# A change to a kernel

A Trainium2 kernel in raw Bass. Each change is traced through the code before it is run; then its result is given, and at the end why.

## The inputs

From the reference program:

~~~python
kernel_name = 'mk_flamingo_gated_d4_seqx_r4_ddd3a8'
~~~

The reference program's inputs, by name, type and shape:

~~~text
x: float32 [4, 512, 256]
ctx_512: float32 [4, 64, 128]
g_xattn: float32 [4]
g_ffn: float32 [4]
L0_xattn_Wk: float32 [256, 256]
L0_xattn_bk: float32 [256]
L0_xattn_Wq: float32 [256, 256]
L0_xattn_bq: float32 [256]
L0_xattn_Wv: float32 [256, 256]
L0_xattn_bv: float32 [256]
L0_xattn_Wck: float32 [128, 256]
L0_xattn_bck: float32 [256]
L0_xattn_Wcq: float32 [256, 256]
L0_xattn_bcq: float32 [256]
L0_xattn_Wcv: float32 [128, 256]
L0_xattn_bcv: float32 [256]
L0_xattn_Wp: float32 [256, 256]
L0_xattn_bp: float32 [256]
L0_ffn_W_fc: float32 [1024, 256]
L0_ffn_b_fc: float32 [1024]
L0_ffn_A_fc: float32 [16, 256]
L0_ffn_B_fc: float32 [1024, 16]
L0_ffn_W_proj: float32 [256, 1024]
L0_ffn_b_proj: float32 [256]
L0_ffn_A_proj: float32 [16, 1024]
L0_ffn_B_proj: float32 [256, 16]
L1_xattn_Wq: float32 [256, 256]
L1_xattn_Wkv: float32 [512, 128]
L1_xattn_Wo: float32 [256, 256]
L1_ffn_W_in: float32 [256, 1024]
L1_ffn_b_in: float32 [1024]
L1_ffn_W_out: float32 [1024, 256]
L1_ffn_b_out: float32 [256]
L2_xattn_Wq: float32 [256, 256]
L2_xattn_bq: float32 [256]
L2_xattn_Wk: float32 [128, 256]
L2_xattn_bk: float32 [256]
L2_xattn_Wv: float32 [128, 256]
L2_xattn_bv: float32 [256]
L2_ffn_w_g: float32 [256, 8]
L2_ffn_c_fc: float32 [8, 256, 1024]
L2_ffn_c_proj: float32 [8, 1024, 256]
L3_xattn_ln1_g: float32 [256]
L3_xattn_ln1_b: float32 [256]
L3_xattn_ln2_g: float32 [256]
L3_xattn_ln2_b: float32 [256]
L3_xattn_a1_wq: float32 [16, 256, 32]
L3_xattn_a1_wk: float32 [16, 256, 32]
L3_xattn_a1_wv: float32 [16, 256, 32]
L3_xattn_a1_li1_w: float32 [512, 256]
L3_xattn_a1_li1_b: float32 [256]
L3_xattn_a1_lnx_g: float32 [256]
L3_xattn_a1_lnx_b: float32 [256]
L3_xattn_a1_lny_g: float32 [256]
L3_xattn_a1_lny_b: float32 [256]
L3_xattn_a1_ln3_g: float32 [256]
L3_xattn_a1_ln3_b: float32 [256]
L3_xattn_a1_li2_w: float32 [256, 1024]
L3_xattn_a1_li2_b: float32 [1024]
L3_xattn_a1_li3_w: float32 [1024, 256]
L3_xattn_a1_li3_b: float32 [256]
L3_xattn_a2_wq: float32 [16, 256, 32]
L3_xattn_a2_wk: float32 [16, 128, 32]
L3_xattn_a2_wv: float32 [16, 128, 32]
L3_xattn_a2_li1_w: float32 [512, 256]
L3_xattn_a2_li1_b: float32 [256]
L3_xattn_a2_lnx_g: float32 [256]
L3_xattn_a2_lnx_b: float32 [256]
L3_xattn_a2_lny_g: float32 [128]
L3_xattn_a2_lny_b: float32 [128]
L3_xattn_a2_ln3_g: float32 [256]
L3_xattn_a2_ln3_b: float32 [256]
L3_xattn_a2_li2_w: float32 [256, 1024]
L3_xattn_a2_li2_b: float32 [1024]
L3_xattn_a2_li3_w: float32 [1024, 256]
L3_xattn_a2_li3_b: float32 [256]
L3_ffn_gate_w: float32 [16, 256]
L3_ffn_gate_bias: float32 [16]
L3_ffn_gate_proj: float32 [16, 352, 256]
L3_ffn_up_proj: float32 [16, 352, 256]
L3_ffn_down_proj: float32 [16, 256, 352]
L3_ffn_shared_gate_w: float32 [704, 256]
L3_ffn_shared_up_w: float32 [704, 256]
L3_ffn_shared_down_w: float32 [256, 704]
~~~

## The kernel

This version passes the check below. Parts that the changes do not touch are left out, as marked.

~~~python
import concourse.bass as bass
from concourse import mybir
from contextlib import ExitStack
F32 = mybir.dt.float32
U32 = mybir.dt.uint32
BF16 = mybir.dt.bfloat16
ALU = mybir.AluOpType
ACT = mybir.ActivationFunctionType
AX, AXY = mybir.AxisListType.X, mybir.AxisListType.XY
RMAX = bass.bass_isa.ReduceOp.max
P = 128
B, T, C = 4, 512, 256
QT = T // P
NT = B * QT
KC = C // P
TC, CC = 64, 128
H = 16
FF = 4 * C
FC = FF // P
D0, D3 = 16, 32
SLOT = 32
G = H * SLOT // P
# ... lines 23 to 25 left out
E3, I3 = 16, 352
NX3 = E3 + 2
IC3 = [128, 128, 96]
EPS = 1e-5
# ... lines 30 to 37 stand in the diff
    "w2a": dict(wq=2 * 256, wk=256, wv=256, bq=2, bk=2, wg=2 * E2),
    "w3a": dict(wq=2 * 512, wk=2 * 512, wv=2 * 512, li1=4 * 256, li2=2 * FF, li3=FC * 256,
                xg=2, xb=2, yg=2, yb=2, g3=2, b3=2, bh=FC),
    "w3b": dict(wq=2 * 512, wk=512, wv=512, li1=4 * 256, li2=2 * FF, li3=FC * 256,
                xg=2, xb=2, yg=1, yb=1, g3=2, b3=2, bh=FC),
    "w3g": dict(gw=2 * E3),
}
ROWS = ["b0v", "b0cv", "b0p", "b0proj", "b1out", "b2v", "ln1g", "ln1b", "ln2g", "ln2b",
# ... lines 46 to 54 left out
def width(pack):
    return sum(PACKS[pack].values())
def program(nc, x_in, ctxT_in, ctx_in, gates_in, packs_in, lora_in, rows_in, e2_in, e3_in,
            slots2, yslots2, slots3, yslots3, out):
    ctx = ExitStack()
    with ctx:
        def sems(stage, names):
# ... lines 62 to 68 stand in the diff
                   ("xn", QT * C), ("xT", KC * T), ("yT", KC * T), ("Pr", 2 * 1024), ("PT", 2 * 1024),
                   ("kv", 10368), ("wa", width("w0a") + width("w0f") + width("w1a")), ("wf", 2 * 2048 + FC)]
        for name, n in regions:
            LAY[name] = (at, n)
            at += n
        arena = ctx.enter_context(nc.sbuf_tensor("arena", [P, at], F32))
        slot_of3 = ctx.enter_context(nc.sbuf_tensor("slot_of3", [P, TOPK3 * NT], U32))
        weight_row3 = ctx.enter_context(nc.sbuf_tensor("weight_row3", [P, NB3], U32))
        batch_row3 = ctx.enter_context(nc.sbuf_tensor("batch_row3", [P, 3], U32))
        batch_u = ctx.enter_context(nc.sbuf_tensor("batch_u", [P, NB3], U32))
        lane_u = ctx.enter_context(nc.sbuf_tensor("lane_u", [P, 1], U32))
        row_of2 = ctx.enter_context(nc.sbuf_tensor("row_of2", [P, 2 * NT], U32))
        spare_u = ctx.enter_context(nc.sbuf_tensor("spare_u", [P, 2 * NT], U32))
        slot_of2 = ctx.enter_context(nc.sbuf_tensor("slot_of2", [P, 2 * NT], U32))
        ident16 = ctx.enter_context(nc.sbuf_tensor("ident16", [P, P], BF16))
        causal16 = ctx.enter_context(nc.sbuf_tensor("causal16", [P, P], BF16))
        zeros = ctx.enter_context(nc.sbuf_tensor("zeros", [P, C], F32))
        def region(name, off=0, n=None):
            a, size = LAY[name]
            n = size - off if n is None else n
            assert off + n <= at - a
            return arena[:, a + off:a + off + n]
        def view(name, pattern, start=0, cols=None, **k):
            return region(name, start, cols).rearrange(pattern, **k)
        PS = ctx.enter_context(nc.psum_tensor("PS", [P, 8, 512], F32))
# ... lines 94 to 96 left out
        ident = region("ident")
        ones = region("ones")
# ... lines 99 to 101 left out
        xT = view("xT", "p (k n) -> p k n", k=KC)
# ... lines 103 to 105 left out
        qT = view("qT", "p (k n) -> p k n", n=T)
        kT = view("kT", "p (k n) -> p k n", n=T)
# ... lines 108 to 111 left out
        row = {n: region("rows", i * C, C) for i, n in enumerate(ROWS)}
# ... lines 113 to 130 left out
        def kv_views(name, off, d):
            nch = H * d // P
# ... lines 133 to 145 left out
        def scratch(n):
            so[0] += n
            assert so[0] <= LAY["small"][1], so[0]
            return small[:, so[0] - n:so[0]]
        stats = scratch(QT * 6)
        mv = scratch(QT * 2)
        rstd = scratch(QT)
        varp = scratch(QT)
        nmax = scratch(64)
        rsum = scratch(64)
        rrec = scratch(64)
# ... lines 157 to 163 stand in the diff
        aw = scratch(3 * 16)
# ... lines 165 to 171 stand in the diff
        J_D, J_E, J_F, J_G, J_H = 12, 16, 20, 24, 40
        class Chain:
            def __init__(self, eng, sem, base=0, it=None, per=0):
                self.eng, self.sem, self.base, self.it, self.per, self.n = eng, sem, base, it, per, 0
# ... lines 176 to 183 left out
            def link(self, ins):
                self.wait(self.mark(ins))
            def close(self):
                assert self.it is None or self.n == self.per, f"{self.sem}: {self.n} steps, {self.per} said"
            def after(self, iterations=1):
                return self.base + self.n * iterations
        def dve_stats(src, tiles):
            nc.vector.memset(carrier, 0.0)
            for t in tiles:
                last = nc.vector.bn_stats(stats[:, 6 * t:6 * t + 6], src(t))
            return last
        def dve_norm(ch, it, src, dst, n=QT, first=0):
# ... lines 196 to 198 left out
            for t in range(n):
                last = v.bn_aggr(mv[:, 2 * t:2 * t + 2], stats[:, 6 * t:6 * t + 6])
# ... lines 201 to 203 left out
            for t in range(n):
                last = v.tensor_scalar(dst(t), src(t), mv[:, 2 * t:2 * t + 1], rstd[:, t:t + 1],
# ... lines 206 to 210 left out
        def pe_to_features(src, nchunk, bank0):
            last = []
# ... lines 213 to 224 left out
        def pe_context(pe, s, kv, wk, wv, kT_src, vdup, ready):
# ... lines 226 to 229 left out
            for b in range(B):
                nc.tensor.matmul(PS[:, 4 + b, 0:H * kv["d"]], vdup(b), wv, start=True, stop=True).then_inc(s["kv_psum"], 1)
        def dve_context(v, s, kv, inmask, bk, bv, tmp, ch):
            hc = P // kv["d"]
            for c in range(kv["nch"]):
# ... lines 235 to 240 left out
                for b in range(B):
                    nc.vector.tensor_tensor(
                        kv["k"][:, c, b, :].rearrange("p (h n) -> p h n", h=hc),
                        src[:, b * TC:(b + 1) * TC].unsqueeze(1).to_broadcast([P, hc, TC]),
                        inmask.unsqueeze(2).to_broadcast([P, hc, TC]), ALU.mult).then_inc(s["kv_ready"], 1)
            for b in range(B):
                v.wait_ge(s["kv_psum"], kv["nch"] + b + 1)
# ... lines 248 to 254 left out
                for j in range(2):
                    nc.vector.tensor_scalar(
                        vb[:, :, j, 0:kv["d"]],
                        src.rearrange("p (r j e) -> p r j e", j=2, e=kv["d"])[:, :, j, :],
                        half[:, j:j + 1], None, ALU.mult).then_inc(s["kv_ready"], 1)
# ... lines 260 to 262 left out
        half = region("in64")
# ... lines 264 to 268 left out
        def widths(t, causal):
            return (list(range(t + 1)), (t + 1) * P) if causal else (list(range(t, QT)), T)
        def span(kt, causal):
            return (kt * P, T) if causal else (0, (kt + 1) * P)
        def turned(kt, causal):
            lo, hi = span(kt, causal)
            n = (hi - lo) // P
            return BYLEN[n].rearrange("p (h q) -> p h q", h=4)
        def per_chunk(cfg):
# ... lines 278 to 286 stand in the diff
        def ring_of(cfg):
            ring, at_step = [], []
            for g, t in STEPS:
                mine = []
                for i, kt in enumerate(widths(t, cfg["causal"])[0]):
                    masked = not cfg["causal"] and kt == t
                    mine.append((len(ring), "d" if masked or i % 2 == 0 else "a", kt))
# ... lines 294 to 301 left out
        def upto(e, ring, r):
# ... lines 303 to 320 left out
        def pe_self(pe, s, it, j, cfg):
# ... lines 322 to 333 left out
                        ins = nc.tensor.matmul(PS[:, 6 + i % 2, 0:nv], cfg["xkv"][:, k, c * P:(c + 1) * P],
                                               cfg["wv"][:, k * nv:(k + 1) * nv], start=k == 0, stop=k == KC - 1)
# ... lines 336 to 343 left out
            def free_bank(r):
                if r >= 3:
                    if ring[r - 3] == "a":
                        pe.wait_ge(s["pT_act"], tally(cfg, it, "pT_act", upto("a", ring, r - 3)))
                    else:
                        pe.wait_ge(s["pT_dve"], tally(cfg, it, "pT_dve", upto("d", ring, r - 3)))
            for n in range(len(STEPS) + 1):
# ... lines 351 to 362 stand in the diff
                    if cfg["causal"]:
                        for hh in range(4):
                            nc.tensor.matmul(PS[:, hh, t * P:w], ident16[:, :], causal16[:, :], start=False, stop=True
                                             ).then_inc(s["scores"], 1)
                if n >= 1:
# ... lines 368 to 377 left out
                    if t == QT - 1:
                        last = mine[-1][0]
                        pe.wait_ge(s["pT_act"], tally(cfg, it, "pT_act", upto("a", ring, last)))
                        pe.wait_ge(s["pT_dve"], tally(cfg, it, "pT_dve", upto("d", ring, last)))
                        c, p = chunk_of(cfg, g)
                        if p == 0 and c >= 1:
                            pe.wait_ge(s["raw"], tally(cfg, it, "raw", c))
                        order = range(QT) if cfg["causal"] else range(QT - 1, -1, -1)
# ... lines 386 to 392 stand in the diff
                        ins.then_inc(s["av"], 1)
                        r, c = out_
                        free_bank(r)
                        pe.wait_ge(s["rrec"], tally(cfg, it, "rrec", c + 1))
                        for t in range(QT):
                            ins = nc.tensor.transpose(PS[:, 4 + r % 3, t * P:(t + 1) * P],
                                                      cfg["shares"][:, t * P:(t + 1) * P], ident)
                        ins.then_inc(s["pT_psum"], 1)
        def turn_copy(cfg, r, kt, t):
            lo, _ = span(kt, cfg["causal"])
            return (turned(kt, cfg["causal"])[:, :, t * P - lo:(t + 1) * P - lo],
                    PS[:, 4 + r % 3, :].rearrange("p (h q) -> p h q", h=4))
        def act_self(act, s, it, j, cfg):
# ... lines 406 to 413 left out
            def exp(n, hh):
                g, t = STEPS[n]
                w = widths(t, cfg["causal"])[1]
                m = n * 4 + hh
# ... lines 418 to 424 stand in the diff
                t = STEPS[n][1]
                mine = [x for x in at_step[n][0] if x[1] == "a"]
                for r, _, kt in mine[first:first + count]:
                    act.wait_ge(s["pT_psum"], tally(cfg, it, "pT_psum", r + 1))
                    to, of = turn_copy(cfg, r, kt, t)
                    nc.scalar.activation(to, of, ACT.Copy).then_inc(s["pT_act"], 1)
            for n in range(len(STEPS) + 1):
                for half in range(2):
# ... lines 433 to 437 left out
                if n >= 1 and at_step[n - 1][1] is not None:
                    c = at_step[n - 1][1][1]
                    act.wait_ge(s["av"], tally(cfg, it, "av", c + 1))
                    nc.scalar.activation(qT[:, c, :], PS[:, 7, :], ACT.Copy).then_inc(s["raw"], 1)
        def dve_self(v, s, it, j, cfg):
# ... lines 443 to 456 left out
            def turn(n, first, count):
                t = STEPS[n][1]
                mine = [x for x in at_step[n][0] if x[1] == "d"]
                for r, _, kt in mine[first:first + count]:
                    v.wait_ge(s["pT_psum"], tally(cfg, it, "pT_psum", r + 1))
                    to, of = turn_copy(cfg, r, kt, t)
                    if not cfg["causal"] and kt == t:
                        ins = nc.vector.tensor_tensor(to, of, region("later").unsqueeze(1).to_broadcast([P, 4, P]),
                                                      ALU.mult)
# ... lines 466 to 494 left out
        def pe_cross(pe, s, it, j, b, cfg):
# ... lines 496 to 498 left out
            for c in range(kv["nch"]):
                if c >= 2:
                    pe.wait_ge(s["q"], it * 4 + (c - 1) * (4 // kv["nch"]))
                for k in range(KC):
                    ins = nc.tensor.matmul(PS[:, 6 + c % 2, :], cfg["wq"][:, k * H * kv["d"] + c * P:k * H * kv["d"] + (c + 1) * P],
                                           xT[:, k, :], start=k == 0, stop=k == KC - 1)
                ins.then_inc(s["q_psum"], 4 // kv["nch"])
            pe.wait_ge(s["q"], it * 4 + 4)
            def scores(t):
                if t >= 2:
                    pe.wait_ge(s["shifted"], it * QT + t - 1)
                per = (P // kv["d"]) * TC
                for c in range(kv["nch"]):
                    bank, col = divmod(c * per, 512)
# ... lines 513 to 519 left out
            for t in range(QT):
# ... lines 521 to 533 left out
                for r in range(H // 2):
                    col = (r % 4) * 2 * (kv["d"] + 1)
# ... lines 536 to 540 left out
        def act_cross(act, s, it, j, b, cfg):
# ... lines 542 to 544 left out
            def exp(t):
                act.wait_ge(s["shifted"], it * QT + t + 1)
# ... lines 547 to 556 left out
        def dve_cross(v, s, it, j, b, cfg, ch):
# ... lines 558 to 561 left out
            for c in range(kv["nch"]):
                v.wait_ge(s["q_psum"], it * 4 + (c + 1) * (4 // kv["nch"]))
                if cfg["bq"] is not None:
                    nc.vector.tensor_scalar(cfg["q"][:, c, :], PS[:, 6 + c % 2, :], cfg["bq"][:, c:c + 1], cfg["scale"],
                                            ALU.add, ALU.mult).then_inc(s["q"], 4 // kv["nch"])
                else:
                    nc.vector.tensor_scalar(cfg["q"][:, c, :], PS[:, 6 + c % 2, :], cfg["scale"], None, ALU.mult
                                            ).then_inc(s["q"], 4 // kv["nch"])
            def shift(t):
# ... lines 571 to 576 left out
                nc.vector.tensor_tensor(
                    region("Pr", (t % 2) * 1024, 1024).rearrange("p (a h n) -> p a h n", a=2, n=TC), sc,
                    mx.rearrange("p (a h) -> p a h", a=2).unsqueeze(3).to_broadcast([P, 2, H // 2, TC]), ALU.subtract
                    ).then_inc(s["shifted"], 1)
# ... lines 581 to 593 left out
        def pe_turn_y(pe, s, it, cfg, y_wait):
            nch = cfg["nch"]
            y_wait()
            for c in range(nch):
                if c >= 2:
                    pe.wait_ge(s[("yT_even", "yT_odd")[c % 2]], it * 2 + (c // 2) * (4 // nch))
# ... lines 600 to 602 left out
                ins.then_inc(s["yT_psum"], 4 // nch)
            pe.wait_ge(s["yT_even"], it * 2 + 2)
            pe.wait_ge(s["yT_odd"], it * 2 + 2)
        def pe_out(s, cfg):
            nch = cfg["nch"]
# ... lines 608 to 613 left out
        def act_yT(act, s, it, cfg):
            for c in range(0, cfg["nch"], 2):
                act.wait_ge(s["yT_psum"], it * 4 + (c + 1) * (4 // cfg["nch"]))
                nc.scalar.activation(qT[:, c, :], PS[:, 6, :], ACT.Copy).then_inc(s["yT_even"], 4 // cfg["nch"])
        def dve_yT(v, s, it, cfg):
            for c in range(1, cfg["nch"], 2):
                v.wait_ge(s["yT_psum"], it * 4 + (c + 1) * (4 // cfg["nch"]))
                nc.vector.tensor_copy(qT[:, c, :], PS[:, 7, :]).then_inc(s["yT_odd"], 4 // cfg["nch"])
# ... lines 622 to 626 left out
        def dve_residual(v, s, it, b, bank0, gate, bias, ch, src=None):
# ... lines 628 to 657 left out
        def act_ffn(act, s, it, j, cfg):
            act.wait_ge(xf["xT_psum"], XT(j))
            cfg["copy_x_act"]()
            for f in range(FC):
                act.wait_ge(s["h_psum"], it * FC + f + 1)
                nc.scalar.activation(hT[:, f, :], PS[:, f % 4, :], ACT.Gelu, bias=cfg["b1"][:, f:f + 1]).then_inc(s["h"], 1)
# ... lines 664 to 684 left out
        def plain_copy_act():
            nc.scalar.activation(xT[:, 0, :], PS[:, 6, :], ACT.Copy).then_inc(xf["xT_act"], 1)
        def plain_copy_dve():
            nc.vector.tensor_copy(xT[:, 1, :], PS[:, 7, :]).then_inc(xf["xT_dve"], 1)
        def XT(j):
            return j * KC + KC
        def scaled_copies(g, bb, g2=None, b2=None):
            def a():
                ins = nc.scalar.activation(xT[:, 0, :], PS[:, 6, :], ACT.Identity, bias=bb[:, 0:1], scale=g[:, 0:1])
                if g2 is not None:
                    ins = nc.scalar.activation(xT2[:, 0, :], PS[:, 6, :], ACT.Identity, bias=b2[:, 0:1],
                                               scale=g2[:, 0:1])
                ins.then_inc(xf["xT_act"], 1)
            def d():
                ins = nc.vector.tensor_scalar(xT[:, 1, :], PS[:, 7, :], g[:, 1:2], bb[:, 1:2], ALU.mult, ALU.add)
                if g2 is not None:
                    ins = nc.vector.tensor_scalar(xT2[:, 1, :], PS[:, 7, :], g2[:, 1:2], b2[:, 1:2],
                                                  ALU.mult, ALU.add)
# ... lines 703 to 736 stand in the diff
        c0o = dict(nch=2, y=y0, wo=w0["wp"])
        c0f = dict(w1=w0f["wfc"], w2=w0f["wproj"], b1=w0f["bfc"],
                  copy_x_act=plain_copy_act, copy_x_dve=plain_copy_dve)
        c1c = dict(kv=kv1, norm=True, wq=w1["wq"], bq=None, scale=D0 ** -0.5, y=y0, q=qT,
                  copy_x_act=plain_copy_act, copy_x_dve=plain_copy_dve)
        c1o = dict(nch=2, y=y0, wo=w1["wo"])
        s0k, s1k = sems("kv0", "kv_psum kv_ready"), sems("kv1", "kv_psum kv_ready")
        ss, sc_, so_, sf = (sems("self", SELF_SEMS), sems("cross", CROSS_SEMS), sems("outproj", OUT_SEMS),
                            sems("ffn", FFN_SEMS))
        sq = sems("quant", "lora_psum folded amax all w1scale w1")
        gate_ready = sems("gate", "ready")["ready"]
        dve_step = sems("dve", "step")["step"]
        done = sems("done", "stages")["stages"]
        STAGE = {n: i + 1 for i, n in enumerate("l01 l1ffn l2a route2 l2moe l3a route3".split())}
        sd = sems("l1ffn", "win_psum win_act win_dve amax amax_all scale xq_act xq h_psum h hq_act hq out_psum "
# ... lines 752 to 758 left out
        def pe_l1ffn(pe):
# ... lines 760 to 771 left out
            with pe.Fori(0, B) as b:
                pe.wait_ge(s["xq"], b + 1)
# ... lines 774 to 834 left out
        def dve_l1ffn(v, base):
            s = sd
            v.memset(scratch(1), 0.0).then_inc(s["h"], 4)
# ... lines 838 to 852 left out
            with v.Fori(0, B) as b:
# ... lines 854 to 857 left out
                nc.vector.tensor_scalar(x, x, -32768.0, ax[:, 10:11], ALU.max, ALU.mult).then_inc(s["xq"], 1)
# ... lines 859 to 889 left out
            v.memset(scratch(1), 0.0).then_inc(done, 1)
            return ch.after()
        s2 = sems("l2a", "kv_psum kv q_psum q vb scores shifted probs pT_psum pT heads")
# ... lines 893 to 896 left out
        p2, pT2 = region("Pr", 0, QT * TC), region("PT", 0, QT * TC)
        def pe_l2a(pe):
            s = s2
            pe.wait_ge(ld["w2a"], 16)
            pe.wait_ge(done, STAGE["l1ffn"])
            for c in range(KC):
                nc.tensor.matmul(PS[:, c, 0:B * TC], w2["wk"][:, c * P:(c + 1) * P], ctxT, start=True, stop=True
                                 ).then_inc(s["kv_psum"], 1)
            for b in range(B):
                nc.tensor.matmul(PS[:, 4 + b, 0:C], ctxdup[:, b].rearrange("p j n -> p (j n)"), w2["wv"],
                                 start=True, stop=True).then_inc(s["kv_psum"], 1)
# ... lines 908 to 912 left out
                        ins = nc.tensor.matmul(PS[:, 6 + c, :], w2["wq"][:, k * C + c * P:k * C + (c + 1) * P],
                                               xT[:, k, :], start=k == 0, stop=k == KC - 1)
# ... lines 915 to 932 left out
        def act_l2a(act):
            s = s2
            with act.Fori(0, B) as b:
                act.wait_ge(xf["xT_psum"], XT(b + J_E))
                plain_copy_act()
                act.wait_ge(s["shifted"], b + 1)
                nc.scalar.activation(p2, p2, ACT.Exp).then_inc(s["probs"], 1)
                act.wait_ge(s["pT_psum"], b + 1)
                nc.scalar.activation(pT2, PS[:, 1, 0:2 * P], ACT.Copy).then_inc(s["pT"], 1)
        def dve_l2a(v, base):
# ... lines 943 to 945 left out
                nc.vector.tensor_scalar(k2T[:, c, :], PS[:, c, 0:B * TC], w2["bk"][:, c:c + 1], None, ALU.add
                                        ).then_inc(s["kv"], 1)
# ... lines 948 to 955 left out
            def batch_row(b, ch, last=False):
# ... lines 957 to 961 left out
                    nc.vector.tensor_scalar(qT[:, c, :], PS[:, 6 + c, :], w2["bq"][:, c:c + 1], None, ALU.add
                                            ).then_inc(s["q"], 1)
# ... lines 964 to 966 left out
                nc.vector.tensor_tensor(p2.rearrange("p (t n) -> p t n", t=QT), sc,
                                        nmax[:, 0:QT].unsqueeze(2).to_broadcast([P, QT, TC]), ALU.subtract
                                        ).then_inc(s["shifted"], 1)
# ... lines 970 to 988 left out
            v.memset(scratch(1), 0.0).then_inc(done, 1)
# ... lines 990 to 1056 left out
        def dve_rank(ch, val, rank, e, n=NT):
# ... lines 1058 to 1077 left out
        def dve_route2(v, base):
# ... lines 1079 to 1085 left out
            masks = temp(2 * NT * E2)
# ... lines 1087 to 1108 left out
            step, cur = 1, 0
            while step < nseg:
# ... lines 1111 to 1113 left out
                step, cur = 2 * step, 1 - cur
# ... lines 1115 to 1121 left out
            spare = temp(nseg)
# ... lines 1123 to 1134 left out
            V.tensor_copy(slot_of2[:, :], slot).then_inc(s["slots"], 1)
            ch.link(V.tensor_scalar(spare, slot, float(S2), None, ALU.min))
            V.tensor_copy(row_of2[:, :], spare).then_inc(s["slots"], 1)
# ... lines 1138 to 1144 left out
        def dve_route3(v, base):
# ... lines 1146 to 1178 left out
            wk = wcomb[:, 0:TOPK3 * NT].rearrange("p (k t) -> p k t", k=TOPK3)
# ... lines 1180 to 1190 left out
            step, cur = 1, 0
            while step < NT:
# ... lines 1193 to 1195 left out
                step, cur = 2 * step, 1 - cur
# ... lines 1197 to 1200 left out
            slots = ST3 * P
# ... lines 1202 to 1207 left out
            step, cur = 1, 0
            while step < E3:
# ... lines 1210 to 1212 left out
                step, cur = 2 * step, 1 - cur
# ... lines 1214 to 1221 left out
            V.tensor_copy(slot_of3[:, :], slot).then_inc(s["slots"], 1)
# ... lines 1223 to 1231 left out
            V.tensor_copy(weight_row3[:, :], row_).then_inc(s["slots"], 1)
# ... lines 1233 to 1271 left out
        def sp_moe2(sp):
# ... lines 1273 to 1278 left out
            def rows(e):
# ... lines 1280 to 1383 left out
        def pool_scatter2(pool):
# ... lines 1385 to 1388 left out
            for k in range(2):
                for t in range(NT):
                    at_ = bass.IndirectOffsetOnAxis(ap=slot_of2[:, k * NT + t:k * NT + t + 1], axis=0)
                    nc.gpsimd.indirect_dma_start(out=slots2, out_offset=at_, in_=XN[:, t, :], in_offset=None
                                                 ).then_inc(s["scattered"], 16)
        def pool_moe2(pool):
# ... lines 1395 to 1403 left out
            for q in range(2):
                for k in range(2):
                    for t in range(q * NT // 2, (q + 1) * NT // 2):
                        at_ = bass.IndirectOffsetOnAxis(ap=row_of2[:, k * NT + t:k * NT + t + 1], axis=0)
# ... lines 1408 to 1467 left out
        def sp_moe3(sp):
            s = s3m
            def rows(j, i):
# ... lines 1471 to 1478 left out
        def pe_moe3(pe):
# ... lines 1480 to 1488 left out
            def batch(jj, i, last=False):
                j = jj * 3 + i
                pe.wait_ge(s[f"w{i}"], jj * 16 + 16)
                pe.wait_ge(s["xT"], j + 1)
# ... lines 1493 to 1526 left out
        def dve_moe3(v):
            s = s3m
            def rows_copy(j, i):
                v.wait_ge(s["xT_psum"], j + 1)
                nc.vector.tensor_copy(xsT3[i].rearrange("p k n -> p (k n)"), PS[:, 6, :]).then_inc(s["xT"], 1)
# ... lines 1532 to 1565 left out
        carrier3 = scratch(1)
        def pool_moe3(pool):
            s = s3m
            def weights(j, i):
# ... lines 1570 to 1572 left out
                at_ = bass.IndirectOffsetOnAxis(ap=batch_row3[:, i:i + 1], axis=0)
                nc.gpsimd.indirect_dma_start(out=wbuf3[i], out_offset=None, in_=e3_in.rearrange("e p n -> (e p) n"),
                                             in_offset=at_).then_inc(s[f"w{i}"], 16)
# ... lines 1576 to 1579 left out
            pool.wait_ge(s["slots"], 2)
            for i in range(3):
                weights(i, i)
            pool.wait_ge(ld["zeroed"], 48)
            pool.wait_ge(xf["xn_ready"], J_H + B)
            for k in range(TOPK3):
                for t in range(NT):
                    at_ = bass.IndirectOffsetOnAxis(ap=slot_of3[:, k * NT + t:k * NT + t + 1], axis=0)
# ... lines 1588 to 1597 left out
            for q in range(B):
                for k in range(TOPK3):
                    for t in range(q * QT, (q + 1) * QT):
                        at_ = bass.IndirectOffsetOnAxis(ap=slot_of3[:, k * NT + t:k * NT + t + 1], axis=0)
                        nc.gpsimd.indirect_dma_start(out=yk3[:, k, t, :], out_offset=None, in_=yslots3, in_offset=at_
                                                     ).then_inc(s[f"gathered{q}"], 16)
        s3k = sems("kv3", "tok xT_psum xT kv_psum kv_ready")
        ca, cd = scaled_copies(w3["xg"], w3["xb"], w3["yg"], w3["yb"])
        c3s = dict(after=c0s, nq=4, nch=4, d=D3, causal=False, wq=w3["wq"], wk=w3["wk"], wv=w3["wv"], xq=xT, xkv=xT2,
                   evac=dict(q="d", k="a", v="d"), dve_q=q3_on_dve, act_k=k3_on_act, dve_v=v3_on_dve,
                   values=value3, shares=region("xT", 0, T), copy_x_act=ca, copy_x_dve=cd)
# ... lines 1609 to 1619 left out
        def pe_context3(pe):
            pe.wait_ge(ld["w3b"], 16)
# ... lines 1622 to 1625 left out
            pe_context(pe, s3k, kv3, w3b["wk"], w3b["wv"], ctx3.rearrange("p (b j n) -> p b j n", b=B, j=2)[:, :, 0, :],
                       lambda b: ctx3[:, b * P:(b + 1) * P], lambda: pe.wait_ge(s3k["xT"], 1))
            pe.wait_ge(s3k["kv_ready"], kv_count(kv3))
        def dve_context3(v, base):
            ch = Chain(v, dve_step, base)
            v.wait_ge(ld["ctx3"], 16)
            dve_norm(ch, N_CTX, lambda t: ctok[:, t, :], lambda t: xn[:, t, 0:CC]).then_inc(s3k["tok"], 1)
            v.wait_ge(s3k["xT_psum"], 1)
            v.wait_ge(ld["w3b"], 16)
            nc.vector.tensor_scalar(ctx3, PS[:, 0, :], w3b["yg"][:, 0:1], w3b["yb"][:, 0:1], ALU.mult, ALU.add
                                    ).then_inc(s3k["xT"], 1)
# ... lines 1637 to 1652 left out
        def dve_l3a(v, base):
            of = lambda z: (lambda t: z[:, t, :])
            def first_norms(b, ch):
# ... lines 1656 to 1659 left out
                dve_norm(ch, nb + 1, of(x1), of(xn)).then_inc(xf["xn_ready"], 1)
            def batch_row(b, ch, last=False):
# ... lines 1662 to 1664 left out
                dve_norm(ch, nb + 2, of(xo), of(xn), first=2).then_inc(xf["xn_ready"], 1)
# ... lines 1666 to 1669 left out
                dve_norm(ch, nb + 4, of(x1), of(xn)).then_inc(xf["xn_ready"], 1)
# ... lines 1671 to 1673 left out
                dve_norm(ch, nb + 5, of(xo), of(xn), first=2).then_inc(xf["xn_ready"], 1)
# ... lines 1675 to 1692 left out
            v.memset(scratch(1), 0.0).then_inc(done, 1)
# ... lines 1694 to 1697 left out
        def _(sp):
            sp.dma_start(X, x_in.rearrange("(t p) c -> p t c", p=P)).then_inc(ld["x"], 16)
            sp.dma_start(region("ctx"), ctxT_in).then_inc(ld["ctx"], 16)
            sp.dma_start(region("rows"), rows_in.rearrange("a n -> (a n)").partition_broadcast(P)).then_inc(ld["small"], 16)
            sp.dma_start(region("gates"), gates_in.rearrange("a n -> (a n)").partition_broadcast(P)).then_inc(ld["small"], 16)
            sp.dma_start(lora, lora_in).then_inc(ld["small"], 16)
            n = width("w0a")
            sp.dma_start(region("wa", 0, n), packs_in["w0a"]).then_inc(ld["w0a"], 16)
            sp.dma_start(region("wa", n + width("w0f"), width("w1a")), packs_in["w1a"]).then_inc(ld["w1a"], 16)
            sp.dma_start(region("wa", n, width("w0f")), packs_in["w0f"]).then_inc(ld["w0f"], 16)
            sp.dma_start(region("wf", 0, width("w1f")), packs_in["w1f"]).then_inc(ld["w1f"], 16)
            sp.wait_ge(cst["ready"], 1)
            sp.dma_start(slots2[0:S2, :].rearrange("(t p) c -> p t c", p=P),
                         zeros[:, :].unsqueeze(1).to_broadcast([P, S2 // P, C])).then_inc(ld["zeroed"], 16)
            sp.dma_start(yslots2[S2:S2 + P, :], zeros[:, :]).then_inc(ld["zeroed"], 16)
            sp.dma_start(slots3.rearrange("(t p) c -> p t c", p=P),
                         zeros[:, :].unsqueeze(1).to_broadcast([P, NB3 * ST3, C])).then_inc(ld["zeroed"], 16)
            sp.wait_ge(done, STAGE["l1ffn"])
            sp.dma_start(region("kv", 0, width("w2a")), packs_in["w2a"]).then_inc(ld["w2a"], 16)
            off = W3_OFF
            for name in ("w3a", "w3b", "w3g"):
                sp.dma_start(region("kv", off, width(name)), packs_in[name]).then_inc(ld[name], 16)
# ... lines 1720 to 1722 left out
            sp.dma_start(ctok, ctx_in.rearrange("p (b c) -> p b c", b=B)).then_inc(ld["ctx3"], 16)
# ... lines 1724 to 1726 left out
            for q in range(B):
                sp.wait_ge(s3m["acc"], 4 + 2 * NT + (q + 1) * TOPK3)
                sp.dma_start(out[q * T:(q + 1) * T, :].rearrange("(t p) c -> p t c", p=P), X[:, q * QT:(q + 1) * QT, :]
                             ).then_inc(ld["stored"], 16)
            sp.wait_ge(ld["stored"], B * 16)
        @block.gpsimd
        def _(pool):
            g = nc.gpsimd
            n = [0]
            def link(ins):
                n[0] += 1
                ins.then_inc(cst["step"], 1)
                pool.wait_ge(cst["step"], n[0])
            def select(out, pattern, op, fill, base, mult):
                return g.affine_select(out=out, in_=out, compare_op=op, fill=fill, base=base, pattern=pattern,
                                       channel_multiplier=mult)
            g.memset(ident, 0.0)
# ... lines 1744 to 1749 stand in the diff
            g.iota(lane_u[:, :], pattern=[[0, 1]], base=0, channel_multiplier=1)
            g.iota(spare_u[:, :], pattern=[[P, 2 * NT]], base=S2, channel_multiplier=1)
            for name in ("ones", "later", "upto", "in16", "in32", "in64", "lower"):
                last = g.memset(region(name), 1.0)
            link(last)
            link(select(ident, [[-1, P]], ALU.not_equal, 1.0, 0, 1))
            link(select(region("causal"), [[-1, P]], ALU.is_ge, NEG, 0, 1))
            link(select(region("later"), [[-1, P]], ALU.is_gt, 0.0, 0, 1))
            link(select(region("upto"), [[1, P]], ALU.is_ge, 0.0, 0, -1))
            for name, w in (("in16", 16), ("in32", 32), ("in64", 64)):
                link(select(region(name), [[-w, P // w]], ALU.is_ge, 0.0, 0, 1))
# ... lines 1761 to 1768 stand in the diff
            def quantise_w1():
                pool.wait_ge(sq["w1scale"], 1)
                for i, w in enumerate((w1f["winT"], w1f["wout"])):
                    w = w.rearrange("p (f c) -> p f c", f=FC)
                    inv, sc = (aw[:, o + 8 * i:o + 8 * i + 8].unsqueeze(2).to_broadcast([P, FC, C]) for o in (16, 32))
# ... lines 1774 to 1789 left out
                    pool_norm(pool, b * 6 + (N_G + i))
            pool_logits(pool, logits3())
            pool_moe3(pool)
        @block.tensor
# ... lines 1794 to 1799 stand in the diff
            def w1_here():
                pe.wait_ge(ld["w1a"], 16)
                pe.wait_ge(s0k["kv_ready"], kv_count(kv0))
            pe_context(pe, s1k, kv1, w1["wk"], w1["wv"], ctxT, lambda b: ctxdup[:, b].rearrange("p j n -> p (j n)"), w1_here)
# ... lines 1804 to 1809 stand in the diff
                pe_cross(pe, sc_, b * 2, None, b, c0c)
                pe_turn_y(pe, so_, b * 2, c0o, lambda: pe.wait_ge(sc_["y"], b * 2 * QT + QT))
                pe_out(so_, c0o)
# ... lines 1813 to 1820 left out
            pe.wait_ge(s2m["masks"], 1)
            masks = temps[:, 2 * NT * E2:4 * NT * E2]
            nc.tensor.matmul(PS[:, 0, 0:2 * NT * E2], region("upto"), masks, start=True, stop=True)
# ... lines 1824 to 1828 left out
            pe.wait_ge(ld["w3a"], 16)
# ... lines 1830 to 1839 left out
            pe.wait_ge(ld["w3g"], 16)
            pe_logits(pe, logits3())
            pe.wait_ge(s3m["chosen"], 1)
            nc.tensor.matmul(PS[:, 0, 0:NT * E3], region("upto"), chosen3, start=True, stop=True)
# ... lines 1844 to 1850 left out
        def _(act):
            act.wait_ge(ld["small"], 48)
            nc.scalar.activation(tg, region("gates"), ACT.Tanh).then_inc(gate_ready, 1)
            act.wait_ge(ld["w0a"], 16)
            act.wait_ge(ld["w0f"], 16)
            act.wait_ge(cst["masks"], 1)
# ... lines 1857 to 1869 left out
            act.wait_ge(ld["w3a"], 16)
            act.wait_ge(ld["w3b"], 16)
# ... lines 1872 to 1885 left out
        def _(v):
            ch = Chain(v, dve_step)
            v.wait_ge(cst["ready"], 1)
            v.wait_ge(ld["small"], 48)
# ... lines 1890 to 1899 stand in the diff
            nc.vector.tensor_reduce(amax[:, 1:2], w0f["wproj"], AX, ALU.max, apply_absolute_value=True).then_inc(sq["amax"], 1)
            dve_context(v, s1k, kv1, region("in16"), None, None, region("y"), ch)
            v.wait_ge(sq["all"], 1)
# ... lines 1903 to 1912 left out
            v.wait_ge(ld["w1f"], 16)
# ... lines 1914 to 1921 left out
            v.wait_ge(ld["x"], 16)
# ... lines 1923 to 1949 left out
            v.memset(scratch(1), 0.0).then_inc(done, 1)
# ... lines 1951 to 1965 left out
def kernel(**inputs):
    import numpy as np
    import concourse.bacc as bacc
    from concourse.bass_utils import run_bass_kernel_spmd
    a = {k: np.asarray(v) for k, v in inputs.items()}
    def chunks(w):
        k, m = w.shape
# ... lines 1973 to 1978 stand in the diff
    f0 = {k[7:]: v for k, v in a.items() if k.startswith("L0_ffn_")}
    x1 = {k[9:]: v for k, v in a.items() if k.startswith("L1_xattn_")}
    f1 = {k[7:]: v for k, v in a.items() if k.startswith("L1_ffn_")}
    x2 = {k[9:]: v for k, v in a.items() if k.startswith("L2_xattn_")}
    f2 = {k[7:]: v for k, v in a.items() if k.startswith("L2_ffn_")}
# ... lines 1984 to 1991 stand in the diff
        "w1f": [chunks(f1["W_in"].T), chunks(f1["W_out"]), column(f1["b_in"])],
        "w2a": [chunks(x2["Wq"]), x2["Wk"], x2["Wv"], column(x2["bq"]), column(x2["bk"]), chunks(f2["w_g"])],
        "w3g": [chunks(f3["gate_w"].T)],
    }
    for name, n in (("w3a", "a1_"), ("w3b", "a2_")):
        w = {k[3:]: v for k, v in x3.items() if k.startswith(n)}
        packs[name] = [chunks(heads(w["wq"])), chunks(heads(w["wk"])), chunks(heads(w["wv"])), chunks(w["li1_w"]),
                       chunks(w["li2_w"]), chunks(w["li3_w"]), column(w["lnx_g"]), column(w["lnx_b"]),
                       column(w["lny_g"]), column(w["lny_b"]), column(w["ln3_g"]), column(w["ln3_b"]),
                       column(w["li2_b"])]
    rows = [x0["bv"], x0["bcv"], x0["bp"], f0["b_proj"], f1["b_out"], x2["bv"], x3["ln1_g"], x3["ln1_b"],
            x3["ln2_g"], x3["ln2_b"], x3["a1_li1_b"], x3["a1_li3_b"], x3["a2_li1_b"], x3["a2_li3_b"], f3["gate_bias"]]
    ctx = a["ctx_512"]
# ... lines 2005 to 2027 left out
    scratch = [nc.dram_tensor(name, (n, C), F32, kind="Internal").ap()
# ... lines 2029 to 2035 left out
~~~

## The check

Each version is built for the chip and then run in the instruction-level simulator with its race detector on. The run must end, and the outputs must be finite and agree with the reference within bounds. A version can fail by a data race, a semaphore race, a deadlock, NaN or inf, wrong values, a read of memory that it has not written, or a refusal by the build. The simulator fills memory that was never written with NaN and refuses most reads of bytes that still belong to an earlier tile.

## Change 1, to the kernel above

~~~diff
--- before.py
+++ after.py
@@ -30,8 +30,8 @@
 ROUND = 12582912.0
 NEG = -1e30
 PACKS = {
-    "w0a": dict(wq=2 * 256, wk=2 * 256, wv=2 * 256, wcq=2 * 256, wck=256, wcv=256, wp=2 * 256,
-                bq=2, bk=2, bcq=2, bck=2),
+    "w0a": dict(wq=2 * 512, wk=2 * 512, wv=2 * 256, wcq=2 * 256, wck=256, wcv=256, wp=2 * 256,
+                bq=4, bk=4, bcq=2, bck=2),
     "w0f": dict(wfc=2 * FF, wproj=FC * 256, bfc=FC),
     "w1a": dict(wq=2 * 256, wk=256, wv=256, wo=2 * 256),
     "w1f": dict(winT=FC * 256, wout=FC * 256, bin=FC),
@@ -62,7 +62,7 @@
             return dict(**{n: ctx.enter_context(nc.semaphore(f"{stage}_{n}")) for n in names.split()})
         LAY, at = {}, 0
         regions = [("X", NT * C), ("rows", NROWS),
-                   ("ident", P), ("ones", P), ("causal", P), ("later", P), ("upto", P), ("ctx", 3 * B * TC),
+                   ("ident", P), ("ones", P), ("causal", P), ("later", P), ("upto", P), ("shift", P), ("ctx", 3 * B * TC),
                    ("in16", 8), ("in32", 4), ("in64", 2), ("lower", E3 * E3), ("gates", 8),
                    ("tgate", 8), ("small", 860),
                    ("qT", 4 * T), ("kT", 4 * T), ("V", QT * 512), ("y", QT * 512), ("spare", 1024),
@@ -157,7 +157,8 @@
         amax = scratch(16)
         mhalf = scratch(4)
         em = scratch(2)
-        bqm = scratch(4)
+        bqm = scratch(8)
+        bk0 = scratch(2)
         carrier = scratch(1)
         cround = scratch(1)
         wcomb = scratch(NT * NX3)
@@ -165,7 +166,7 @@
         ax = scratch(16)
         mv3 = mv.rearrange("p (t k) -> p t k", k=2)
         ld = sems("ld", "zeroed x ctx small w0a w0f w1a w1f w2a w3a w3b w3g stored ctx3")
-        cst = sems("const", "step ready masks")
+        cst = sems("const", "step ready masks shifted packed")
         norm = sems("norm", "var rstd")
         xf = sems("features", "xn_ready xT_psum xT_act xT_dve")
         N_L01, N_D, N_E, N_F, N_CTX, N_G, N_H = 0, 12, 16, 20, 24, 25, 49
@@ -278,9 +279,17 @@
             return SLOT // cfg["d"]
         def chunk_of(cfg, g):
             return g // per_chunk(cfg), g % per_chunk(cfg)
-        def sum_col(cfg, g, t, hh):
-            c, p = chunk_of(cfg, g)
-            return ((c * QT + t) * 4 + hh) * per_chunk(cfg) + p
+        def head_of(cfg, g, hh):
+            c, turn = chunk_of(cfg, g)
+            if per_chunk(cfg) == 1:
+                return c, c, 4 * c + hh
+            half = (hh % 2) ^ turn
+            return 2 * c + half, c, 8 * c + 4 * half + hh
+        def strip_of(cfg, h):
+            return h * cfg["d"] % P // SLOT * SLOT
+        def sum_col(cfg, t, h):
+            c, rest = divmod(h, P // cfg["d"])
+            return (c * QT + t) * (P // cfg["d"]) + rest
         def sums_of(cfg, c):
             n = QT * 4 * per_chunk(cfg)
             return slice(c * n, (c + 1) * n)
@@ -351,12 +360,12 @@
                 if n < len(STEPS):
                     g, t = STEPS[n]
                     kts, w = widths(t, cfg["causal"])
-                    kc = chunk_of(cfg, g)[0]
                     for hh in range(4):
                         if n >= 1:
                             pe.wait_ge(s["probs"], tally(cfg, it, "probs", (n - 1) * 4 + hh + 1))
-                        rows = slice(32 * hh, 32 * hh + 32)
-                        ins = nc.tensor.matmul(PS[:, hh, 0:w], qT[rows, g, t * P:(t + 1) * P], kT[rows, kc, 0:w],
+                        rows = slice(SLOT * hh, SLOT * hh + SLOT)
+                        qc, kc, _ = head_of(cfg, g, hh)
+                        ins = nc.tensor.matmul(PS[:, hh, 0:w], qT[rows, qc, t * P:(t + 1) * P], kT[rows, kc, 0:w],
                                                start=True, stop=not cfg["causal"])
                         if not cfg["causal"]:
                             ins.then_inc(s["scores"], 1)
@@ -386,7 +395,9 @@
                         for i, kt in enumerate(order):
                             lo, hi = span(kt, cfg["causal"])
                             for hh in range(4):
-                                ins = nc.tensor.matmul(PS[32 * hh:32 * hh + 32, 7, lo:hi], cfg["values"](kt, g, hh),
+                                h = head_of(cfg, g, hh)[2]
+                                at_ = strip_of(cfg, h)
+                                ins = nc.tensor.matmul(PS[at_:at_ + SLOT, 7, lo:hi], cfg["values"](kt, h),
                                                        turned(kt, cfg["causal"])[:, hh, :], start=p == 0 and i == 0,
                                                        stop=p == per_chunk(cfg) - 1 and i == QT - 1)
                     if out_ is not None:
@@ -418,7 +429,7 @@
                 act.wait_ge(s["nmax"], tally(cfg, it, "nmax", m + 1))
                 if m >= 6:
                     act.wait_ge(s["pT_psum"], tally(cfg, it, "pT_psum", at_step[(m - 6) // 4][0][-1][0] + 1))
-                col = sum_col(cfg, g, t, hh)
+                col = sum_col(cfg, t, head_of(cfg, g, hh)[2])
                 nc.scalar.activation(PRB[m % 6][:, 0:w], PS[:, hh, 0:w], ACT.Exp, bias=nmax[:, m:m + 1],
                                      accum_out=rsum[:, col:col + 1]).then_inc(s["probs"], 1)
             def turn(n, first, count):
@@ -703,34 +714,45 @@
                 ins.then_inc(xf["xT_dve"], 1)
             return a, d
         w0, w0f, w1, w3, w3b = W["w0a"], W["w0f"], W["w1a"], W["w3a"], W["w3b"]
-        V0 = region("V", 0, QT * H * SLOT).rearrange("p (t c p2 h e) -> p t c p2 h e", t=QT, c=2, p2=2, h=4)
+        V0 = region("V", 0, QT * H * SLOT).rearrange("p (t h x e) -> p t h x e", t=QT, h=H // 2, x=2)
         y0 = region("y", 0, QT * H * D0).rearrange("p (t c) -> p t c", t=QT)
         V3 = region("V", 0, QT * H * D3).rearrange("p (t c) -> p t c", t=QT)
         y3 = region("y", 0, QT * H * D3).rearrange("p (t c) -> p t c", t=QT)
+        wq0, wk0 = region("spare", T, 2 * C), w0["wq"][:, 0:2 * C]
+        b0qk = region("wa", 2 * 512 + 2 * 512 + 4 * 512 + 2 * 256, 8)
+        def pe_shift():
+            nc.tensor.matmul(PS[:, 3, 0:8], region("shift"), b0qk, start=True, stop=True).then_inc(cst["shifted"], 1)
+        def dve_biases(v, ch):
+            v.wait_ge(cst["shifted"], 1)
+            ch.link(nc.vector.tensor_copy(bqm[:, 4:8], PS[:, 3, 1:8:2]))
+            nc.vector.tensor_scalar(bqm[:, 0:4:2], w0["bq"][:, 0:4:2], D0 ** -0.5, None, ALU.mult)
+            nc.vector.tensor_scalar(bqm[:, 1:4:2], bqm[:, 4:6], D0 ** -0.5, None, ALU.mult)
+            nc.vector.tensor_tensor(bk0, w0["bk"][:, 0:4:2], bqm[:, 6:8], ALU.add).then_inc(cst["masks"], 1)
         def q0_on_act(c, bank):
             for p in range(2):
                 ins = nc.scalar.activation(qT[:, 2 * c + p, :], PS[:, bank, :], ACT.Identity,
                                            bias=bqm[:, 2 * c + p:2 * c + p + 1], scale=em[:, p:p + 1])
             return ins
         def k0_on_dve(c, bank):
-            return nc.vector.tensor_scalar(kT[:, c, :], PS[:, bank, :], w0["bk"][:, c:c + 1], None, ALU.add)
+            return nc.vector.tensor_scalar(kT[:, c, :], PS[:, bank, :], bk0[:, c:c + 1], None, ALU.add)
         def v0_on_dve(t, bank):
-            of = PS[:, bank, 0:C].rearrange("p (c h p2 e) -> p c p2 h e", c=2, h=4, p2=2)
-            bias = row["b0v"].rearrange("p (c h p2 e) -> p c p2 h e", c=2, h=4, p2=2)
-            for p in range(2):
-                ins = nc.vector.tensor_tensor(V0[:, t, :, p, :, p * D0:(p + 1) * D0], of[:, :, p], bias[:, :, p], ALU.add)
+            of = PS[:, bank, 0:C].rearrange("p (h x e) -> p h x e", x=2, e=D0)
+            bias = row["b0v"].rearrange("p (h x e) -> p h x e", x=2, e=D0)
+            for x in range(2):
+                ins = nc.vector.tensor_tensor(V0[:, t, :, x, x * D0:(x + 1) * D0], of[:, :, x, :], bias[:, :, x, :],
+                                              ALU.add)
             return ins
-        def value0(kt, g, hh):
-            return V0[:, kt, g // 2, g % 2, hh, :]
+        def value0(kt, h):
+            return V0[:, kt, h // 2, h % 2, :]
         def q3_on_dve(c, bank):
             return nc.vector.tensor_scalar(qT[:, c, :], PS[:, bank, :], D3 ** -0.5, None, ALU.mult)
         def k3_on_act(c, bank):
             return nc.scalar.activation(kT[:, c, :], PS[:, bank, :], ACT.Copy)
         def v3_on_dve(t, bank):
             return nc.vector.tensor_copy(V3[:, t, :], PS[:, bank, :])
-        def value3(kt, g, hh):
-            return V3[:, kt, (g * 4 + hh) * D3:(g * 4 + hh + 1) * D3]
-        c0s = dict(after=None, nq=2, nch=2, d=D0, causal=True, wq=w0["wq"], wk=w0["wk"], wv=w0["wv"], xq=xT, xkv=xT,
+        def value3(kt, h):
+            return V3[:, kt, h * D3:(h + 1) * D3]
+        c0s = dict(after=None, nq=2, nch=2, d=D0, causal=True, wq=wq0, wk=wk0, wv=w0["wv"], xq=xT, xkv=xT,
                    evac=dict(q="a", k="d", v="d"), act_q=q0_on_act, dve_k=k0_on_dve,
                    dve_v=v0_on_dve, values=value0, shares=region("spare", 0, T), copy_x_act=plain_copy_act, copy_x_dve=plain_copy_dve)
         c0c = dict(kv=kv0, norm=False, wq=w0["wcq"], bq=w0["bcq"], scale=D0 ** -0.5, y=y0, q=kT)
@@ -1744,6 +1766,7 @@
             g.memset(region("causal"), 0.0)
             g.memset(mhalf, -0.5)
             g.memset(zeros[:, :], 0.0)
+            g.memset(region("shift"), 0.0)
             g.memset(cround, ROUND)
             g.memset(region("V"), 0.0)
             g.iota(batch_u[:, :], pattern=[[1, NB3]], base=0, channel_multiplier=0)
@@ -1761,8 +1784,17 @@
                 link(select(region(name), [[w, P // w]], ALU.is_ge, 0.0, w - 1, -1))
             g.tensor_copy(ident16[:, :], ident)
             g.tensor_copy(causal16[:, :], region("causal"))
+            link(select(region("shift"), [[1, P]], ALU.not_equal, 1.0, -D0, -1))
             select(view("lower", "p (i j) -> p i j", i=E3), [[1, E3], [-1, E3]], ALU.is_gt, 0.0, 0, 0
                    ).then_inc(cst["ready"], 1)
+            pool.wait_ge(ld["w0a"], 16)
+            for to, of in ((wq0, w0["wq"]), (wk0, w0["wk"])):
+                to = to.rearrange("p (k h x e) -> p k h x e", k=4, h=4, x=2)
+                of = of.rearrange("p (k x h s) -> p k x h s", k=4, x=2, h=4)
+                for x in range(2):
+                    last = g.tensor_copy(to[:, :, :, x, :], of[:, :, x, :, 0:D0])
+                link(last)
+            g.memset(carrier3, 0.0).then_inc(cst["packed"], 1)
             pool.wait_ge(sq["amax"], 1)
             link(g.partition_all_reduce(amax[:, 2:4], amax[:, 0:2], P, RMAX))
             g.tensor_copy(amax[:, 6:8], amax[:, 2:4]).then_inc(sq["all"], 1)
@@ -1794,6 +1826,8 @@
         def _(pe):
             pe.wait_ge(ld["ctx"], 16)
             pe.wait_ge(cst["ready"], 1)
+            pe.wait_ge(ld["w0a"], 16)
+            pe_shift()
             def w0_here():
                 pe.wait_ge(ld["w0a"], 16)
             pe_context(pe, s0k, kv0, w0["wck"], w0["wcv"], ctxT, lambda b: ctxdup[:, b].rearrange("p j n -> p (j n)"), w0_here)
@@ -1804,6 +1838,7 @@
             pe.wait_ge(s1k["kv_ready"], kv_count(kv1))
             pe.wait_ge(ld["small"], 48)
             pe_lora()
+            pe.wait_ge(cst["packed"], 1)
             with pe.Fori(0, B) as b:
                 pe_self(pe, ss, b, b * 3, c0s)
                 pe.wait_ge(ss["pT_dve"], y_done(c0s, b, 1))
@@ -1890,10 +1925,7 @@
             v.wait_ge(ld["w0a"], 16)
             ch.link(nc.vector.tensor_reduce(em, region("in16").rearrange("p (a j) -> p j a", j=2), AX, ALU.add))
             ch.link(nc.vector.tensor_scalar(em, em, D0 ** -0.5, None, ALU.mult))
-            for c in range(2):
-                ins = nc.vector.tensor_tensor(bqm[:, 2 * c:2 * c + 2], em, w0["bq"][:, c:c + 1].to_broadcast([P, 2]),
-                                              ALU.mult)
-            ins.then_inc(cst["masks"], 1)
+            dve_biases(v, ch)
             dve_context(v, s0k, kv0, region("in16"), w0["bck"], row["b0cv"], region("y"), ch)
             v.wait_ge(ld["w0f"], 16)
             nc.vector.tensor_reduce(amax[:, 0:1], w0f["wfc"], AX, ALU.max, apply_absolute_value=True)
@@ -1973,6 +2005,10 @@
         return w.reshape(k // P, P, m).transpose(1, 0, 2).reshape(P, -1)
     def column(v):
         return v.reshape(-1, P).T
+    def slots(w):
+        z = np.zeros(w.shape[:-1] + (H, SLOT), w.dtype)
+        z[..., :D0] = w.reshape(w.shape[:-1] + (H, D0))
+        return z.reshape(w.shape[:-1] + (H * SLOT,))
     def heads(w):
         return w.transpose(1, 0, 2).reshape(w.shape[1], -1)
     x0 = {k[9:]: v for k, v in a.items() if k.startswith("L0_xattn_")}
@@ -1984,8 +2020,8 @@
     x3 = {k[9:]: v for k, v in a.items() if k.startswith("L3_xattn_")}
     f3 = {k[7:]: v for k, v in a.items() if k.startswith("L3_ffn_")}
     packs = {
-        "w0a": [chunks(x0["Wq"]), chunks(x0["Wk"]), chunks(x0["Wv"]), chunks(x0["Wcq"]), x0["Wck"],
-                x0["Wcv"], chunks(x0["Wp"]), column(x0["bq"]), column(x0["bk"]), column(x0["bcq"]),
+        "w0a": [chunks(slots(x0["Wq"])), chunks(slots(x0["Wk"])), chunks(x0["Wv"]), chunks(x0["Wcq"]), x0["Wck"],
+                x0["Wcv"], chunks(x0["Wp"]), column(slots(x0["bq"])), column(slots(x0["bk"])), column(x0["bcq"]),
                 column(x0["bck"])],
         "w0f": [chunks(f0["W_fc"].T), chunks(f0["W_proj"].T), column(f0["b_fc"])],
         "w1a": [chunks(x1["Wq"].T), x1["Wkv"].T[:, :C], x1["Wkv"].T[:, C:], chunks(x1["Wo"].T)],
~~~

### Trace

1. The diff, in order.
- PACKS: `w0a` gets wq and wk of 1024 columns each, bq and bk of 4.
- LAY: a new region `shift` of 128 columns.
- Scratch: `bqm` 4 to 8, new `bk0` of 2. Semaphores: `cst` gains `shifted` and `packed`.
- `head_of`, `strip_of` and a new `sum_col` remap heads to strips and sum columns.
- `pe_self`: score operands use `qc, kc`; AV output rows use `strip_of`. `exp` uses the new `sum_col`.
- V0, value0 and value3 are re-indexed. `wq0` is in `spare`, `wk0` in the first 512 columns of w0 wk, `b0qk` in `wa`.
- `pe_shift` writes PS bank 3; `dve_biases` reads it and increments `masks`. `k0_on_dve` uses `bk0`.
- Pool: memset and select of `shift`, then packing copies, then `packed`. PE: a wait on w0a and `pe_shift`, a wait on `packed`. DVE: `dve_biases` in place of the bqm loop.
- Host: `slots` pads wq, wk, bq and bk.

2. Head map for layer 0, d=16, `per_chunk` = 2. g=0: c=0, turn=0, half = hh%2, so heads 0, 5, 2, 7 for hh 0..3. g=1: half flips, giving heads 4, 1, 6, 3. g=3: c=1, heads 12, 9, 14, 11. All sixteen heads occur once. Strips, h*16%128//32*32: heads 0, 5, 2, 7 give 0, 64, 32, 96; heads 4, 1, 6, 3 give 64, 0, 96, 32. Each strip receives one head per turn, and each pair (0,1), (4,5) shares a strip over the two turns. `start` is set at p=0 only, so the second turn accumulates into the same strip. V0 puts even heads in the low half and odd heads in the high half of the slot. That closes. For d=32, head = 4g+hh, and the strip is 32*hh as before.

3. `sum_col` at d=16: (c*4+t)*8 + h%8, at most 63, within `rsum` of 64. At d=32: (c*4+t)*4 + rest, at most 63. The share views that read this order are left out; the new order within a tile is by head, which matches strips holding the pair h, h+1.

4. Query and key placement. The packed weight column is k*128 + h*32 + x*16 + e, from source k*256 + x*128 + h*32 + e. With k = (contraction chunk, c), half x of partition row h*32 holds head 8c+4x+h. Query chunk 2c+half with `em[:, half]` keeps that half only, and kT chunk c pairs with it. Head 8c+4*half+hh is right.

5. Biases. bq padded has 512 entries, so columns 0..3 hold heads 4j..4j+3 in 32-row slots. The shift matrix should move rows by 16: select with base -16, pattern +j, multiplier -1 puts 1.0 at j = p+16, so output row j takes input row j-16. Columns 1:8:2 of the eight give the odd halves of bq and bk. The formula is right if `b0qk` covers bq and bk.

6. Does it cover them? In pack order: wq 1024, wk to 2048, wv 512 to 2560, wcq 512 to 3072, wck to 3328, wcv to 3584, wp 512 to 4096. bq is at 4096..4099 and bk at 4100..4103. The width is 4096+12 = 4108. The code says `region("wa", 2 * 512 + 2 * 512 + 4 * 512 + 2 * 256, 8)`: 1024+1024+2048+512 = 4608. The host list has the same order as the dict, so no reordering explains it. Columns 4608..4615 lie 500 columns into the w0f part, which begins at n = 4108, inside wfc.

7. Who writes 4608..4615, and is that ordered? The sync engine issues `sp.dma_start(region("wa", n, width("w0f")), ...)`, whose increment goes to `ld["w0f"]`. PE before `pe_shift()` waits for `ld["ctx"]`, `cst["ready"]` and `ld["w0a"]`. None of these follows w0f, which is issued after w0a and w1a. The Trainium skill, in "DMA: Bandwidth & Descriptors", states that nothing orders DMAs across the engines and that only the full completion increment of that DMA says its data has landed. So the matmul reads bytes a pending DMA is to write, with no edge either way. The DVE's later wait on w0f is behind `dve_biases` and does not order the PE read. If the bytes are still unwritten, they hold NaN and the product is NaN; if landed, the biases are wrong weights.

8. Are the packing copies sound? For wq0 the destination is `spare` columns 512..1023, distinct from the shares at 0..511. For wk0 the destination is the first half of its own source. The x=0 copy writes k=1 to columns 128+h*32+0..15. The x=1 copy reads for k=0 columns 128+h*32+0..15, the same bytes. k=3, x=0 likewise writes 384+h*32, which k=1, x=1 has as source. So the second copy finds the first copy's output, and `link(last)` comes only after both. There is thus no wait between two dependent Pool instructions, and even in program order the keys of heads 4..7 are replaced. The x=0 copy also overlaps itself: k=1 reads 256.. before k=2 writes there in ascending order, which closes for that copy alone.

9. Remaining places. `PS[:, 3, 0:8]` in `pe_shift` is followed by context matmuls that start on low banks and 4+b; the lines for the key chunks are left out, with nch=2, so bank 3 reuse cannot be told there. `dve_biases`: `ch.link` orders the copy before its readers; `em` is unread there. `bk0` is read by the DVE after a long chain. `masks` is incremented once, by the last instruction; ACT waits 1. `carrier3` is defined before the block. Pool has PSUM nowhere.

10. Weighing. The deadlock question closes: `packed` depends only on w0a, and `shifted` only on ctx, ready and w0a. Two faults stand. The first met is the `b0qk` read of w0f columns, unordered with the w0f DMA on every schedule; the second is the in-place wk packing, unordered between two Pool copies and wrong in value as well. Both are conflicts that a race detector names before outputs are compared. A report of NaN from unwritten bytes is the main alternative. The forecast is a data race at the shift matmul or at the key packing.

Verdict before the run: it fails with a data race (chance of passing: 3 in 100).

### Result

The version read memory that it had not written, or went out of bounds.

~~~text
RuntimeError: Attempt to read data for sbuf tensor arena (id: 6) accessed memory that's uninitialized
~~~

## Trying a fix

Steps 6 and 7 found it: the uninitialized part of `arena` is `b0qk`, columns 4608..4615 of `wa`, inside `wfc` before its DMA lands. It must start at 4096, where `bq` lies. Step 8 is mistaken: `wk0` lies in the spent `wq` columns, not in `wk`.

~~~diff
--- before.py
+++ after.py
@@ -720,5 +720,5 @@
         y3 = region("y", 0, QT * H * D3).rearrange("p (t c) -> p t c", t=QT)
         wq0, wk0 = region("spare", T, 2 * C), w0["wq"][:, 0:2 * C]
-        b0qk = region("wa", 2 * 512 + 2 * 512 + 4 * 512 + 2 * 256, 8)
+        b0qk = region("wa", 2 * 512 + 2 * 512 + 4 * 512, 8)
         def pe_shift():
             nc.tensor.matmul(PS[:, 3, 0:8], region("shift"), b0qk, start=True, stop=True).then_inc(cst["shifted"], 1)
~~~

Columns 4096..4103 are exactly `bq` and `bk`, and the wait on `ld["w0a"]` covers them. The key copies read `wk` and write the first 512 columns of `wq`, which the earlier `link(last)` releases, so they do not disturb their source. No count or space total changes. The remaining risk is a left-out line that writes `spare` columns 512..1023 or indexes the packed weights by another pitch. A pass is likely. Chance of passing: 77 in 100.

The patched version passed the check.

The run confirms the read now lies inside the part that `ld["w0a"]` covers, on the simulator; the patched version was not run on a chip. The patch cures the fault and gives up no overlap and no part of the change: it adds no wait, and only the `b0qk` line differs. The new offset is still a literal sum, so another resize of `w0a` would need it recounted.

## Why change 1 failed

The rule that decides comes from the check: a version fails by a read of memory that it has not written. Before the change, the biases were read through `w0["bq"]` and `w0["bk"]`, with no literal offset into `wa`, and behind a wait on `ld["w0a"]`.

A chip would be harmed. "DMA: Bandwidth & Descriptors" in the Trainium skill says only a transfer's own full completion count shows its data landed, so the read returns old SBUF bytes or `wfc` weights. Either way, by the code, `bqm` and `bk0` are wrong. This was not run on a chip.

The trace in hindsight. Steps 6 and 7 found the offset and the missing wait. The miss is the class: step 7 says "If the bytes are still unwritten, they hold NaN", and step 10 made a race the first report and kept NaN from unwritten bytes only as the main alternative. The check names a read of unwritten memory as a failure of its own. The `w0f` transfer is the first write to those columns in the printed code, and the read stands near the start of PE's stream, while the transfer is the third of the packs.

Step 8's finding on the key packing is false, and it starts in step 1, which puts `wk0` in `wk`. The code has `wk0` as `w0["wq"][:, 0:2 * C]`, the first half of `wq`, so the key copies read `wk` and write `wq`, and no copy overwrites its own source. The query copies read `wq` before that, and `link(last)` stands between the two pairs. The patched version keeps these lines and passes. Step 10 was therefore false in counting the key packing as a second fault and in saying that a race detector would name it: only the `b0qk` offset was at fault.

To carry over. When a packed weight layout is resized, add up every literal offset against the pack table. If it falls in another DMA's part that the reader does not wait for, nothing wrote it earlier, and the reader runs before that DMA has started, forecast an unwritten read before a race.
